# A change to a kernel

A Trainium2 kernel in raw Bass for eight cores. Each change is traced through the code before it is run; then its result is given, and at the end why.

## The inputs

From the reference program:

~~~python
kernel_name = 'mk_seq_postln_d1_jaxref_1024_321f17'
~~~

The reference program's inputs, by name, type and shape, before any split over the cores:

~~~text
L0_attn_hidden_states: float32 [8, 4096, 1024]
L0_attn_scaling: float32 [64]
L0_attn_qkv_w: float32 [1536, 1024]
L0_attn_qkv_b: float32 [1536]
L0_attn_o_w: float32 [1024, 1024]
L0_attn_o_b: float32 [1024]
L0_ffn_gate_w: float32 [1024, 8]
L0_ffn_gate_bias: float32 [8]
L0_ffn_w_gate: float32 [8, 1024, 512]
L0_ffn_w_up: float32 [8, 1024, 512]
L0_ffn_w_down: float32 [8, 512, 1024]
L0_ffn_sw_gate: float32 [1024, 1024]
L0_ffn_sw_up: float32 [1024, 1024]
L0_ffn_sw_down: float32 [1024, 1024]
~~~

## The kernel

This version passes the check below. Parts that the changes do not touch are left out, as marked.

~~~python
import math
import numpy as np
import concourse.bass as bass
import concourse.mybir as mybir
from concourse.bass_utils import run_bass_kernel_spmd
F32 = mybir.dt.float32
BF16 = mybir.dt.bfloat16
I32 = mybir.dt.int32
AF = mybir.ActivationFunctionType
ALU = mybir.AluOpType
AX = mybir.AxisListType
R_SOFTPLUS_0 = 1.442695041
NEG_C = -60.0
LN_EPS = 1e-5
ROUTED_SCALE = 2.5
RSQRT_SEED = 0x5F3759DF
S, D, H, KVH, DH = 4096, 1024, 16, 4, 64
E, I, SHI = 8, 512, 1024
QC = 512
NT = QC // 128
KT = S // 128
DI = D // 128
NQ = H // 2
N_QC = S // QC
NSUB = S // 128
IC = I // 128
SIC = SHI // 128
G = N_QC * NQ * KT
PER = NQ * KT
BT = 512
NBLK = 23
VW = KVH * 65
SIDE_FROM = 4
SIDE_RATE = 1.4
A_ORDER = [1, 2, 3, 4, 5, 6, 0, 7]
class Own:
    def __init__(self, nc, eng, name):
        self.eng = eng
        self.sem = nc.alloc_semaphore(name)
        self.n = 0
    def mark(self, instr):
        instr.then_inc(self.sem, 1)
        self.n += 1
        return self.n
    def settle(self):
        if self.n:
            self.eng.wait_ge(self.sem, self.n)
class Side:
    def __init__(self, post, query):
        self.post, self.query = post, query
        self.main = self.q = None
        self.within = False
        self.due = []
    def advance(self):
        if self.q is not None:
            if next(self.q):
                self.q = None
        elif self.due and not self.within:
            self.q = self.query(self.due.pop(0))
            next(self.q)
        elif self.main is not None:
            end = next(self.main, None)
            if end is None:
                self.main = None
            else:
                self.within = not end
    def group(self, n):
        rel = n % PER
        if n % KT == 8 and n // KT + 1 < G // KT:
            self.due.append(n // KT + 1)
        if rel == SIDE_FROM and n >= PER:
            assert self.main is None
            self.main = self.post(n // PER - 1)
        if rel >= SIDE_FROM:
            for _ in range(int((rel - SIDE_FROM + 1) * SIDE_RATE) - int((rel - SIDE_FROM) * SIDE_RATE)):
                self.advance()
    def last(self):
        assert self.main is None and not self.due
        self.main = self.post(N_QC - 1)
        while self.main is not None:
            self.advance()
class Tiles:
    def __init__(self):
        self.n = 0
    def next(self):
        self.n += 1
        return self.n - 1
def view(t, off, dims):
    a = t.ap()
    return bass.AP(a.tensor, off, [[a.ap[0][0], a.ap[0][1]]] + dims)
def build_program():
    nc = bass.Bass("TRN2", target_bir_lowering=False)
    sy, pe, vc, sc, gp = nc.sync, nc.tensor, nc.vector, nc.scalar, nc.gpsimd
    x_h = nc.dram_tensor("x", [S, D], F32, kind="ExternalInput").ap()
    wqkv_h = nc.dram_tensor("wqkv", [D, 1536], F32, kind="ExternalInput").ap()
    bqkv_h = nc.dram_tensor("bqkv", [1536], F32, kind="ExternalInput").ap()
    scal_h = nc.dram_tensor("scaling", [DH], F32, kind="ExternalInput").ap()
    wo_h = nc.dram_tensor("wo", [D, D], F32, kind="ExternalInput").ap()
    bo_h = nc.dram_tensor("bo", [D], F32, kind="ExternalInput").ap()
    wgate_h = nc.dram_tensor("wgate", [D, E], F32, kind="ExternalInput").ap()
    bgate_h = nc.dram_tensor("bgate", [E], F32, kind="ExternalInput").ap()
    wg_h = nc.dram_tensor("wg", [E, D, I], F32, kind="ExternalInput").ap()
    wu_h = nc.dram_tensor("wu", [E, D, I], F32, kind="ExternalInput").ap()
    wd_h = nc.dram_tensor("wd", [E, I, D], F32, kind="ExternalInput").ap()
    swg_h = nc.dram_tensor("swg", [D, SHI], F32, kind="ExternalInput").ap()
    swu_h = nc.dram_tensor("swu", [D, SHI], F32, kind="ExternalInput").ap()
    swd_h = nc.dram_tensor("swd", [SHI, D], F32, kind="ExternalInput").ap()
    out_h = nc.dram_tensor("out", [S, D], F32, kind="ExternalOutput").ap()
    xt_h = nc.dram_tensor("xt", [N_QC, 128, DI * QC], BF16, kind="Internal").ap()
    r_h = nc.dram_tensor("r2", [S, D], F32, kind="Internal").ap()
    xg_h = nc.dram_tensor("xg", [E * S, D], BF16, kind="Internal").ap()
    ewb_h = nc.dram_tensor("ewb", [E * 3 * 128, 4096], BF16, kind="Internal").ap()
    y_h = nc.dram_tensor("y", [NBLK * BT, D], F32, kind="Internal").ap()
    def sb(name, cols, dt):
        return nc.alloc_sbuf_tensor(name, [128, cols], dt)
    KTb = sb("KTb", 2 * S, BF16)
    V = sb("V", KT * VW, BF16)
    wq = sb("wq", DI * D, BF16)
    xq = sb("xq", DI * QC, BF16)
    QT = sb("QT", NQ * QC, BF16)
    P = sb("P", 4 * 2 * QC, BF16)
    attnT = sb("attnT", NT * D, BF16)
    aF = sb("aF", DI * QC, BF16)
    wo = sb("wo_b", DI * D, BF16)
    swg = sb("swg_b", DI * SHI, BF16)
    swu = sb("swu_b", DI * SHI, BF16)
    swd = sb("swd_b", SIC * D, BF16)
    r1 = sb("r1", NT * D, F32)
    x1b = sb("x1b", NT * D, BF16)
    hb = sb("hb", SIC * QC, BF16)
    th = sb("th", 2 * QC, F32)
    boB = sb("boB", D, F32)
    vbB = sb("vbB", KVH * DH, F32)
    wgb = sb("wgb", DI * E, BF16)
    identb = sb("identb", 128, BF16)
    trib = sb("trib", 128, BF16)
    onesb = sb("onesb", 128, BF16)
    zeros = sb("zeros", D, BF16)
    bgB = sb("bgB", E, F32)
    scal64 = nc.alloc_sbuf_tensor("scal64", [64, 4], F32)
    scale128 = sb("scale128", 1, F32)
    bq = sb("bq", 10, F32)
    beff = sb("beff", NQ, F32)
    low8 = sb("low8", 64, F32)
    inc8 = sb("inc8", 64, F32)
# ... lines 146 to 162 left out
    MK = sb("MK", NSUB * 16, F32)
    W = sb("W", NSUB * 2, F32)
    RW = sb("RW", NSUB * 2, F32)
    prod = sb("prod", 512, F32)
    den = sb("den", 4, F32)
    ridx = sb("ridx", NSUB * 2, I32)
    pidx = sb("pidx", NSUB * 2, I32)
    blk = sb("blk", 24 * 8, F32)
    blk2 = sb("blk2", 24 * 4, F32)
    bbx = sb("bbx", 16, F32)
    xidx = sb("xidx", 24, I32)
    widx = sb("widx", 72, I32)
    psS = nc.alloc_psum_tensor("psS", [128, 2048], F32)
    psO = nc.alloc_psum_tensor("psO", [128, 1024], F32)
    psX = nc.alloc_psum_tensor("psX", [128, 1024], F32)
    psXb = psX.bitcast(BF16)
    ewt = [[KTb[:, 0:4096], KTb[:, 4096:8192], V[:, 0:4096]], [wq[:, 0:4096], wq[:, 4096:8192], QT[:, 0:4096]]]
    xrow = [xq[:, 0:4096], V[:, 4096:8192]]
    xT = [P, aF]
    ystage = [swg.bitcast(F32), swu.bitcast(F32)]
    yrow = [swd.bitcast(F32), wo.bitcast(F32)]
    at32, xb32 = attnT.bitcast(F32), x1b.bitcast(F32)
    rrow = [r1[:, j * D:(j + 1) * D] for j in range(4)]
    rrow += [at32[:, 0:D], at32[:, D:2 * D], xb32[:, 0:D], xb32[:, D:2 * D]]
    NR = len(rrow)
    v_own = Own(nc, vc, "v_own")
    a_own = Own(nc, sc, "a_own")
    g_own = Own(nc, gp, "g_own")
    sem = nc.alloc_semaphore
    small_in = sem("small_in")
    masks = sem("masks_made")
    consts = sem("consts_made")
    sp_in, sp_out = sem("softplus_in"), sem("softplus_out")
    wkv_in, wq_in, wo_in, sw_in = sem("wkv_in"), sem("wq_in"), sem("wo_in"), sem("sw_in")
    xa_in = [sem(f"xa_in{s}") for s in range(4)]
    xa_cast = sem("xa_cast")
    x_done = sem("side_done")
    x_free = [sem(f"side_free{b}") for b in range(2)]
    kv_done = sem("kv_done")
    k_put, v_put = sem("k_put"), sem("v_put")
    xt_out = [sem(f"xt_out{i}") for i in range(2)]
    xq_in = sem("xq_in")
    scores, probs, pv, merged = sem("scores"), sem("probs"), sem("pv"), sem("merged")
    r1_in = [sem(f"r1_in{j}") for j in range(4)]
    r_out = [sem(f"r_out{j}") for j in range(4)]
    x1b_made = sem("x1b_made")
    th_made = sem("th_made")
    sel_made = sem("sel_made")
    rows_made = sem("rows_made")
    rows_out = sem("rows_out")
    blank = sem("rows_blank")
    ew_out = sem("ew_out")
    table = sem("table_made")
# ... lines 216 to 231 left out
    qtile = {}
    turned = {}
    downs = {}
    def bank(k):
        return psX[:, (k % 2) * 512:(k % 2 + 1) * 512]
    def bankb(k):
        return psXb[:, (k % 2) * 1024:(k % 2 + 1) * 1024]
    def seen(eng, k):
        eng.wait_ge(x_free[k % 2], k // 2 + 1)
    def tensor_program():
        tiles = Tiles()
        def take():
            k = tiles.next()
            if k >= 2:
                pe.wait_ge(x_free[k % 2], k // 2)
            return k
        pe.wait_ge(consts, 1)
        pe.wait_ge(wkv_in, 16)
        for i, c in enumerate(A_ORDER):
            buf = xq if i % 2 == 0 else aF
            for s in range(NT):
                k = take()
                pe.wait_ge(xa_cast, 4 * i + s + 1)
                for di in range(DI):
                    mm = pe.transpose(bankb(k)[:, di * 128:(di + 1) * 128],
                                      x1b[:, s * D + di * 128:s * D + (di + 1) * 128], identb[:])
                mm.then_inc(x_done, 1)
                turned["a", i, s] = k
            seen(pe, turned["a", i, 2])
            seen(pe, turned["a", i, 3])
            for kk in range(2):
                if i:
                    pe.wait_ge(k_put, 2 * (i - 1) + kk + 1)
                for di in range(DI):
                    mm = pe.matmul(psS[:, kk * 512:(kk + 1) * 512],
                                   hb[:, di * 512 + kk * 128:di * 512 + (kk + 1) * 128],
                                   buf[:, di * QC:(di + 1) * QC], start=(di == 0), stop=(di == DI - 1))
                mm.then_inc(kv_done, 1)
            for s in range(NT):
                if i and s % 2 == 0:
                    pe.wait_ge(v_put, 2 * (i - 1) + s // 2 + 1)
                for di in range(DI):
                    mm = pe.matmul(psS[:, 1024 + s * 256:1024 + (s + 1) * 256],
                                   buf[:, di * QC + s * 128:di * QC + (s + 1) * 128],
                                   hb[:, di * 512 + 256:(di + 1) * 512], start=(di == 0), stop=(di == DI - 1))
                if s % 2 == 1:
                    mm.then_inc(kv_done, 1)
        def pe_query(g):
            c, p = divmod(g, NQ)
            k = take()
            if p == 0 and c:
                pe.wait_ge(xq_in, 16 * c)
            for di in range(DI):
                mm = pe.matmul(bank(k), wq[:, di * D + p * 128:di * D + (p + 1) * 128],
                               xq[:, di * QC:(di + 1) * QC], start=(di == 0), stop=(di == DI - 1))
                if di < DI - 1:
                    yield False
# ... lines 289 to 291 left out
        def pe_post(c):
            pe.wait_ge(merged, NQ * (c + 1))
            tk = []
            for j in range(NT):
# ... lines 296 to 306 left out
            for j in range(NT):
                seen(pe, tk[j])
                for m in range(2):
                    k = take()
                    for di in range(DI):
                        mm = pe.matmul(bank(k), aF[:, di * QC + j * 128:di * QC + (j + 1) * 128],
                                       wo[:, di * D + m * 512:di * D + (m + 1) * 512],
                                       start=(di == 0), stop=(di == DI - 1))
# ... lines 315 to 335 left out
            for j in range(NT):
                seen(pe, tk[j])
                for di in range(DI):
                    mm = pe.matmul(bank(k)[:, j * E:(j + 1) * E], aF[:, di * QC + j * 128:di * QC + (j + 1) * 128],
                                   wgb[:, di * E:(di + 1) * E], start=(di == 0), stop=(di == DI - 1))
                if j < NT - 1:
# ... lines 342 to 345 left out
            for ic in range(SIC):
                for w in (swg, swu):
                    k = take()
                    for di in range(DI):
                        mm = pe.matmul(bank(k), w[:, di * SHI + ic * 128:di * SHI + (ic + 1) * 128],
                                       aF[:, di * QC:(di + 1) * QC], start=(di == 0), stop=(di == DI - 1))
                        if di < DI - 1:
                            yield False
# ... lines 354 to 370 left out
            for j in range(NT):
                for m in range(2):
                    k = take()
                    if j == 0 and m == 0:
                        seen(pe, hk[SIC - 2])
                    for ic in range(SIC):
# ... lines 377 to 385 left out
                    yield True
        pe.wait_ge(wq_in, 16)
        for _ in pe_query(0):
            pass
        pe.wait_ge(k_put, 2 * N_QC)
        pe.wait_ge(v_put, 2 * N_QC)
        side = Side(pe_post, pe_query)
        def pv_tile(m):
            g, kt = divmod(m, KT)
            slot = (m % 4) * 2 * QC
            for hd in range(2):
                gv = 2 * ((g % NQ) // 4) + hd
                for qt in range(NT):
                    mm = pe.matmul(psO[:, hd * 512 + qt * 65:hd * 512 + (qt + 1) * 65],
                                   P[:, slot + hd * QC + qt * 128:slot + hd * QC + (qt + 1) * 128],
                                   V[:, kt * VW + gv * 65:kt * VW + (gv + 1) * 65],
                                   start=(kt == 0 and qt == 0), stop=(kt == KT - 1), skip_group_check=True)
            return mm
        for n in range(G + 2):
            if n < G:
                g, kt = divmod(n, KT)
                p = g % NQ
                so = (n % 2) * 1024
                kc = (p // 4) * S + kt * 128
                if kt == 0:
                    seen(pe, qtile[g])
                if n >= 2:
                    pe.wait_ge(probs, n - 1)
                pe.matmul(psS[:, so:so + QC], KTb[0:64, kc:kc + 128], QT[0:64, p * QC:(p + 1) * QC],
                          start=True, stop=True, tile_position=(0, 0))
                pe.matmul(psS[:, so + QC:so + 2 * QC], KTb[64:128, kc:kc + 128], QT[64:128, p * QC:(p + 1) * QC],
                          start=True, stop=True, tile_position=(64, 0)).then_inc(scores, 1)
                side.group(n)
            else:
                pe.wait_ge(probs, n - 1)
            m = n - 2
            if m >= 0 and m % KT:
                if m % KT == 1:
                    if m // KT:
                        pe.wait_ge(merged, m // KT)
                    pv_tile(m - 1)
                mm = pv_tile(m)
                if m % KT == KT - 1:
                    mm.then_inc(pv, 1)
        side.last()
        def turn(b):
            pe.wait_ge(xr_in[b % 2], 16 * (b // 2 + 1))
            for j in range(NT):
                t = NT * b + j
                if t >= 2:
                    pe.wait_ge(xt_put[t % 2], t // 2)
                else:
                    seen(pe, tiles.n - 2 + (tiles.n + t) % 2)
                for di in range(DI):
                    mm = pe.transpose(bankb(t)[:, di * 128:(di + 1) * 128],
                                      xrow[b % 2][:, j * D + di * 128:j * D + (di + 1) * 128], identb[:])
                mm.then_inc(t_done, 1)
        turn(0)
        for b in range(NBLK):
# ... lines 445 to 447 left out
            for ic in range(IC):
                n = IC * b + ic
                for w, put, done in ((0, sg_made, g_done), (1, h_made, u_done)):
                    if n >= 2:
                        pe.wait_ge(put, n - 1)
                    for di in range(DI):
                        mm = pe.matmul(psS[:, (n % 2) * 1024 + w * 512:(n % 2) * 1024 + (w + 1) * 512],
                                       ewt[b % 2][w][:, di * I + ic * 128:di * I + (ic + 1) * 128],
                                       xT[b % 2][:, di * BT:(di + 1) * BT], start=(di == 0), stop=(di == DI - 1))
# ... lines 457 to 467 left out
                        h0 = (b % 2) * 2048 + ic * BT + j * 128
                        mm = pe.matmul(psO[:, m * 512:(m + 1) * 512], hb[:, h0:h0 + 128],
                                       ewt[b % 2][2][:, ic * D + m * 512:ic * D + (m + 1) * 512],
                                       start=(ic == 0), stop=(ic == IC - 1))
                    mm.then_inc(y_done, 1)
    def scalar_program():
        tiles = Tiles()
        sc.wait_ge(sp_in, 1)
        a_own.mark(sc.activation(scal64[:, 1:2], scal64[:, 1:2], AF.Exp, scale=-1.0))
        a_own.settle()
        sc.activation(scal64[:, 1:2], scal64[:, 1:2], AF.Ln, bias=1.0).then_inc(sp_out, 1)
        def keys(i, kk):
            c = A_ORDER[i]
            sc.wait_ge(kv_done, 4 * i + kk + 1)
            sc.activation(KTb[:, kk * S + c * QC:kk * S + (c + 1) * QC], psS[:, kk * 512:(kk + 1) * 512],
                          AF.Identity, bias=bq[:, NQ + kk:NQ + kk + 1]).then_inc(k_put, 1)
        for i in range(N_QC):
            buf = xq if i % 2 == 0 else aF
            if i >= 2:
                sc.wait_ge(kv_done, 4 * (i - 1))
                if A_ORDER[i - 2]:
                    sc.wait_ge(xt_out[i % 2], 16 * (i // 2))
            for s in range(NT):
                k = tiles.next()
                sc.wait_ge(x_done, k + 1)
                sc.copy(view(buf, s * 128, [[QC, DI], [1, 128]]),
                        view(psXb, (k % 2) * 1024, [[128, DI], [1, 128]])).then_inc(x_free[k % 2], 1)
                if i and s in (1, 3):
                    keys(i - 1, s // 2)
        keys(N_QC - 1, 0)
        keys(N_QC - 1, 1)
        def act_query(g):
            tiles.next()
            for _ in range(DI - 1):
                yield False
            yield True
        def act_post(c):
            for j in range(NT):
# ... lines 506 to 520 left out
            for _ in range(NT - 1):
                yield False
            sc.wait_ge(x_done, k + 1)
            sc.activation(st[:, 0:32], bank(k)[:, 0:32], AF.Tanh, scale=0.5).then_inc(x_free[k % 2], 1)
            yield True
            for ic in range(SIC):
                k = tiles.next()
                for _ in range(DI - 1):
                    yield False
                sc.wait_ge(x_done, k + 1)
                sc.activation(th[:, (ic % 2) * QC:(ic % 2 + 1) * QC], bank(k), AF.Tanh, scale=0.5).then_inc(th_made, 1)
                yield True
                tiles.next()
# ... lines 534 to 544 left out
        for _ in act_query(0):
            pass
        side = Side(act_post, act_query)
        for n in range(G):
            sc.wait_ge(scores, n + 1)
            sc.activation(P[:, (n % 4) * 2 * QC:(n % 4 + 1) * 2 * QC], psS[:, (n % 2) * 1024:(n % 2 + 1) * 1024],
                          AF.Exp, bias=NEG_C).then_inc(probs, 1)
            if n:
# ... lines 553 to 555 left out
        def turn_out(b):
            for j in (0, 2):
                t = NT * b + j
                sc.wait_ge(t_done, t + 1)
                sc.copy(view(xT[b % 2], j * 128, [[BT, DI], [1, 128]]),
                        view(psXb, 0, [[128, DI], [1, 128]])).then_inc(xt_put[0], 1)
        turn_out(0)
        for b in range(NBLK):
            for ic in range(IC):
                n = IC * b + ic
                sc.wait_ge(g_done, n + 1)
                if n >= 2:
                    sc.wait_ge(h_made, n - 1)
                sc.activation(th[:, (n % 2) * BT:(n % 2 + 1) * BT], psS[:, (n % 2) * 1024:(n % 2) * 1024 + 512],
                              AF.Silu).then_inc(sg_made, 1)
            if b + 1 < NBLK:
                turn_out(b + 1)
            for j in range(NT):
                n = 8 * b + 2 * j
                sc.wait_ge(y_done, n + 1)
                if b >= 2 and j == 0:
                    sc.wait_ge(y_out[b % 2], 64 * (b // 2))
                sc.copy(ystage[b % 2][:, j * D:j * D + 512], psO[:, 0:512]).then_inc(y_put[0], 1)
        for t in range(NSUB):
            if t % 4 == 0:
                sc.wait_ge(ln_made, t // 4 + 1)
            o = 60 + (t // 4 % 2) * 16
            sc.activation(rrow[t % NR], rrow[t % NR], AF.Identity, scale=lnt[:, o + t % 4:o + t % 4 + 1],
                          bias=lnt[:, o + 4 + t % 4:o + 5 + t % 4]).then_inc(o_made, 1)
    def vector_program():
        tiles = Tiles()
        def free(k, instr):
            instr.then_inc(x_free[k % 2], 1)
# ... lines 589 to 592 left out
        vc.memset(onesb[:], 1.0)
        vc.memset(zeros[:], 0.0)
        vc.memset(cnt[:], 0.0)
        vc.memset(view(V, 64, [[VW, KT], [65, KVH]]), 1.0).then_inc(masks, 1)
        vc.wait_ge(consts, 1)
        vc.wait_ge(small_in, 16 * 14)
        v_own.mark(vc.tensor_scalar_add(bgB[:], bgB[:], 0.5))
        v_own.mark(vc.tensor_scalar_mul(scal64[:, 1:2], scal64[:, 0:1], -1.0))
        v_own.settle()
        v_own.mark(vc.tensor_max(scal64[:, 1:2], scal64[:, 0:1], scal64[:, 1:2]))
        v_own.settle()
        vc.tensor_single_scalar(scal64[:, 2:3], scal64[:, 0:1], 0.0, ALU.max).then_inc(sp_in, 1)
        vc.wait_ge(sp_in, 1)
        def cast(i, s):
            vc.wait_ge(xa_in[s], 16 * (i + 1))
            if i:
                vc.wait_ge(x_done, 4 * (i - 1) + s + 1)
            vc.tensor_copy(x1b[:, s * D:(s + 1) * D], r1[:, s * D:(s + 1) * D]).then_inc(xa_cast, 1)
        def values(i, h):
            c = A_ORDER[i]
            vc.wait_ge(kv_done, 4 * i + 2 + h + 1)
            for s in (2 * h, 2 * h + 1):
                ins = vc.tensor_tensor(view(V, (4 * c + s) * VW, [[65, KVH], [1, DH]]),
                                       view(psS, 1024 + s * 256, [[DH, KVH], [1, DH]]),
                                       view(vbB, 0, [[DH, KVH], [1, DH]]), ALU.add)
            ins.then_inc(v_put, 1)
        for s in range(NT):
            cast(0, s)
        vc.wait_ge(sp_out, 1)
        v_own.mark(vc.tensor_add(scal64[:, 3:4], scal64[:, 2:3], scal64[:, 1:2]))
        v_own.settle()
        v_own.mark(vc.tensor_scalar_mul(scal64[:, 3:4], scal64[:, 3:4], R_SOFTPLUS_0 / math.sqrt(DH)))
        v_own.settle()
        v_own.mark(vc.tensor_copy(scale128[0:64, 0:1], scal64[:, 3:4]))
        v_own.mark(vc.tensor_copy(scale128[64:128, 0:1], scal64[:, 3:4]))
        v_own.settle()
        v_own.mark(vc.tensor_tensor(beff[:, 0:NQ], bq[:, 0:NQ], view(scale128, 0, [[0, NQ]]), ALU.mult))
        for i in range(1, N_QC):
            for s in range(NT):
                cast(i, s)
                if s in (1, 3):
                    values(i - 1, s // 2)
        values(N_QC - 1, 0)
        values(N_QC - 1, 1)
        for i in range(N_QC * NT):
            tiles.next()
        def dve_query(g):
            p = g % NQ
            k = tiles.next()
            for _ in range(DI - 1):
                yield False
            vc.wait_ge(x_done, k + 1)
            free(k, vc.tensor_scalar(QT[:, p * QC:(p + 1) * QC], bank(k), scale128[:, 0:1], beff[:, p:p + 1],
                                     ALU.mult, ALU.add))
            yield True
        def turn_out(k, j):
            vc.wait_ge(x_done, k + 1)
            free(k, vc.tensor_copy(view(aF, j * 128, [[QC, DI], [1, 128]]),
                                   view(psXb, (k % 2) * 1024, [[128, DI], [1, 128]])))
        MV, VA, RS, NM, TT = 48, 56, 60, 64, 68
# ... lines 653 to 669 left out
        def dve_post(c):
# ... lines 671 to 679 left out
            for j in range(NT):
                for m in range(2):
# ... lines 682 to 686 left out
                    free(k, vc.tensor_tensor(half, bank(k), half, ALU.add))
                    seen(vc, k)
                    v_own.mark(vc.bn_stats(lnt[:, 12 * j + 6 * m:12 * j + 6 * m + 6], half))
                    yield True
# ... lines 691 to 697 left out
            if c:
                vc.wait_ge(rows_out, 128 * c)
            for i in range(7):
                if i in (0, 2, 4, 6):
# ... lines 702 to 822 left out
        def dve_place(c, k):
# ... lines 824 to 839 left out
            vc.tensor_copy(ridx[:, 8 * c:8 * c + 8], RW[:, 8 * c:8 * c + 8]).then_inc(rows_made, 1)
            seen(vc, k)
            yield
            if c == N_QC - 1:
                gt = view(blk, 0, [[8, 8], [1, 8]])
                v_own.mark(vc.tensor_tensor(gt, view(cnt, 0, [[1, 8], [0, 8]]), view(half8, 0, [[0, 8], [1, 8]]),
# ... lines 846 to 864 left out
                yield
                v_own.mark(vc.tensor_single_scalar(eb, eb, float(E - 1), ALU.min))
                v_own.settle()
                v_own.mark(vc.tensor_tensor(ob, view(blk2, 0, [[1, 24], [0, 8]]), view(iota8, 0, [[0, 24], [1, 8]]),
# ... lines 869 to 880 left out
                v_own.settle()
                v_own.mark(vc.tensor_single_scalar(xi, xi, float(E * S // 4 - 1), ALU.min))
                v_own.mark(vc.tensor_scalar(eb, eb, 384.0, iotap[:, 0:1], ALU.mult, ALU.add))
                v_own.settle()
# ... lines 885 to 901 left out
        for _ in dve_query(0):
            pass
        side = Side(dve_post, dve_query)
        def merge(g):
            p = g % NQ
            vc.wait_ge(pv, g + 1)
            v_own.mark(vc.reciprocal(view(mrgR, 0, [[4, 2], [1, 4]]), view(psO, 64, [[512, 2], [65, 4]])))
            v_own.settle()
            vc.tensor_tensor(view(attnT, p * 128, [[64, 2], [D, 4], [1, 64]]),
                             view(psO, 0, [[512, 2], [65, 4], [1, 64]]),
                             view(mrgR, 0, [[4, 2], [1, 4], [0, 64]]), ALU.mult).then_inc(merged, 1)
            vc.wait_ge(merged, g + 1)
        vc.wait_ge(xt_out[1], 16 * 4)
        for n in range(G):
            if n % KT == 2 and n > 2:
                merge(n // KT - 1)
            side.group(n)
        merge(G // KT - 1)
        side.last()
        def turn_out2(b):
            for j in (1, 3):
                t = NT * b + j
                vc.wait_ge(t_done, t + 1)
                vc.tensor_copy(view(xT[b % 2], j * 128, [[BT, DI], [1, 128]]),
                               view(psXb, 1024, [[128, DI], [1, 128]])).then_inc(xt_put[1], 1)
        turn_out2(0)
        for b in range(NBLK):
            for ic in range(IC):
# ... lines 930 to 932 left out
                vc.tensor_tensor(hb[:, (b % 2) * 2048 + ic * BT:(b % 2) * 2048 + (ic + 1) * BT],
                                 th[:, (n % 2) * BT:(n % 2 + 1) * BT],
                                 psS[:, (n % 2) * 1024 + 512:(n % 2) * 1024 + 1024], ALU.mult).then_inc(h_made, 1)
            if b + 1 < NBLK:
                turn_out2(b + 1)
            for j in range(NT):
                n = 8 * b + 2 * j + 1
                vc.wait_ge(y_done, n + 1)
                if b >= 2 and j == 0:
                    vc.wait_ge(y_out[b % 2], 64 * (b // 2))
                vc.tensor_copy(ystage[b % 2][:, j * D + 512:(j + 1) * D], psO[:, 512:1024]).then_inc(y_put[1], 1)
# ... lines 944 to 967 left out
    def gpsimd_program():
        def rounded(dst, src, cols):
            return gp.dma_start(dst.ap().rearrange("p (c i) -> p c i", i=cols),
                                src.rearrange("(c p) i -> p c i", p=128))
# ... lines 972 to 977 left out
        gp.iota(iotap[:], pattern=[[0, 1]], base=0, channel_multiplier=1, allow_small_or_imprecise_dtypes=True)
        gp.wait_ge(masks, 1)
        gp.affine_select(out=trib[:], in_=trib[:], compare_op=ALU.is_gt, fill=0.0, base=0,
                         pattern=[[1, 128]], channel_multiplier=-1)
        gp.affine_select(out=low8[:], in_=low8[:], compare_op=ALU.is_gt, fill=0.0, base=0,
                         pattern=[[1, 8], [-1, 8]], channel_multiplier=0)
        gp.affine_select(out=inc8[:], in_=inc8[:], compare_op=ALU.is_ge, fill=0.0, base=0,
                         pattern=[[1, 8], [-1, 8]], channel_multiplier=0)
        gp.affine_select(out=low4[:], in_=low4[:], compare_op=ALU.is_gt, fill=0.0, base=0,
                         pattern=[[1, 4], [-1, 4]], channel_multiplier=0)
        g_own.mark(gp.memset(identb[:], 0.0))
        g_own.settle()
        gp.affine_select(out=identb[:], in_=identb[:], compare_op=ALU.not_equal, fill=1.0, base=0,
                         pattern=[[-1, 128]], channel_multiplier=1).then_inc(consts, 1)
        rounded(wq, wqkv_h[:, 0:1024], D).then_inc(wq_in, 16)
        gp.wait_ge(wq_in, 16)
        rounded(wo, wo_h, D).then_inc(wo_in, 16)
        rounded(wgb, wgate_h, E).then_inc(sw_in, 16)
        rounded(swg, swg_h, SHI).then_inc(sw_in, 16)
        rounded(swu, swu_h, SHI).then_inc(sw_in, 16)
        rounded(swd, swd_h, D).then_inc(sw_in, 16)
        def expert_rounded(e, m):
            src = (wg_h[e], wu_h[e], wd_h[e])[m]
            cols = I if m < 2 else D
            r = (e * 3 + m) * 128
            gp.dma_start(ewb_h[r:r + 128, :].rearrange("p (c i) -> p c i", i=cols),
                         src.rearrange("(c p) i -> p c i", p=128)).then_inc(ew_out, 16)
        for c in range(N_QC):
            if c < N_QC - 1:
                gp.wait_ge(merged, NQ * c + 4)
                for i in range(4 * c, min(4 * c + 4, 24)):
                    expert_rounded(i // 3, i % 3)
            gp.wait_ge(rows_made, c + 1)
            gp.wait_ge(blank, 16 * E * (c + 1))
            for j in range(NT):
                for k in range(2):
                    i = (NT * c + j) * 2 + k
                    gp.indirect_dma_start(xg_h[:, :], bass.IndirectOffsetOnAxis(ap=ridx[:, i:i + 1], axis=0),
                                          x1b[:, j * D:(j + 1) * D], None).then_inc(rows_out, 16)
        xg4 = xg_h.rearrange("(r a) d -> r (a d)", a=4)
        gp.wait_ge(table, 1)
        gp.wait_ge(ew_out, 16 * 24)
        def rows(b):
            if b == 0:
                gp.wait_ge(rows_out, 128 * N_QC)
            if b >= 2:
                gp.wait_ge(t_done, NT * (b - 1))
            gp.indirect_dma_start(xrow[b % 2], None, xg4,
                                  bass.IndirectOffsetOnAxis(ap=xidx[:, b:b + 1], axis=0)).then_inc(xr_in[b % 2], 16)
        def weights(b, m, s):
            gp.indirect_dma_start(ewt[b % 2][m], None, ewb_h[:, :],
                                  bass.IndirectOffsetOnAxis(ap=widx[:, 3 * b + m:3 * b + m + 1], axis=0)).then_inc(s, 16)
        for b in range(NBLK):
            if b < 2:
# ... lines 1032 to 1034 left out
                rows(b)
            else:
                rows(b)
                gp.wait_ge(u_done, IC * (b - 1))
# ... lines 1039 to 1047 left out
                gp.wait_ge(s_made, t - 3)
            for k in range(2):
                gp.indirect_dma_start(yrow[k][:, (t % 4) * D:(t % 4 + 1) * D], None, y_h[:, :],
                                      bass.IndirectOffsetOnAxis(ap=pidx[:, 2 * t + k:2 * t + k + 1], axis=0),
                                      ).then_inc(yr_in[t % 4], 16)
    def sync_program():
        sy.dma_start(scal64[:, 0:1], scal_h.rearrange("(d a) -> d a", a=1)).then_inc(small_in, 16)
        for c in range(10):
            sy.dma_start(bq[:, c:c + 1], bqkv_h[c * 128:(c + 1) * 128].rearrange("(p a) -> p a", a=1),
                         allow_slow_non_contiguous=True).then_inc(small_in, 16)
        for dst, src, n in ((boB, bo_h, D), (vbB, bqkv_h[1280:1536], KVH * DH), (bgB, bgate_h, E)):
            sy.dma_start(dst[:, 0:n], bass.AP(src.tensor, src.offset, [[0, 128], [1, n]])).then_inc(small_in, 16)
        def turned_out(i):
            c = A_ORDER[i]
            if c:
                seen(sy, turned["a", i, 2])
                seen(sy, turned["a", i, 3])
                buf = xq if i % 2 == 0 else aF
                sy.dma_start(xt_h[c], buf[:, :]).then_inc(xt_out[i % 2], 16)
        for i, c in enumerate(A_ORDER):
            for s in range(NT):
                if i:
                    sy.wait_ge(xa_cast, 4 * (i - 1) + s + 1)
                row = c * QC + s * 128
                sy.dma_start(r1[:, s * D:(s + 1) * D], x_h[row:row + 128, :]).then_inc(xa_in[s], 16)
            if i >= 1:
                turned_out(i - 1)
        turned_out(N_QC - 1)
        def residual(c):
            for j in range(NT):
                if c:
                    sy.wait_ge(r_out[j], 16 * c)
                else:
                    sy.wait_ge(xa_cast, 4 * N_QC)
                row = c * QC + j * 128
                sy.dma_start(r1[:, j * D:(j + 1) * D], x_h[row:row + 128, :]).then_inc(r1_in[j], 16)
        def result(c):
            for j in range(NT):
                seen(sy, downs[c, j, 0])
                seen(sy, downs[c, j, 1])
                row = c * QC + j * 128
                sy.dma_start(r_h[row:row + 128, :], r1[:, j * D:(j + 1) * D]).then_inc(r_out[j], 16)
        def blank_rows(c):
            if c:
                sy.wait_ge(rows_out, 128 * c)
            else:
                sy.wait_ge(masks, 1)
            for e in range(E):
                row = e * S + c * QC
                sy.dma_start(xg_h[row:row + QC, :].rearrange("(p a) d -> p a d", a=4),
                             view(zeros, 0, [[0, 4], [1, D]])).then_inc(blank, 16)
        residual(0)
        blank_rows(0)
        for c in range(N_QC):
            if c + 1 < N_QC:
                sy.wait_ge(x_done, qtile[NQ * c + NQ - 1] + 1)
                if c == 0:
                    sy.wait_ge(xt_out[0], 16 * 3)
                    sy.wait_ge(xt_out[1], 16 * 4)
                sy.dma_start(xq[:, :], xt_h[c + 1]).then_inc(xq_in, 16)
            if c:
                result(c - 1)
                residual(c)
                blank_rows(c)
        result(N_QC - 1)
        def rload(t):
            if t < NR:
                for j in range(4):
                    sy.wait_ge(r_out[j], 16 * N_QC)
                if t >= 6:
                    sy.wait_ge(rows_out, 128 * N_QC)
            else:
                sy.wait_ge(o_out[t % NR], 16 * (t // NR))
            sy.dma_start(rrow[t % NR], r_h[t * 128:(t + 1) * 128, :]).then_inc(rr_in[t % NR], 16)
        for t in range(NR):
            rload(t)
# ... lines 1124 to 1129 left out
        for t in range(NSUB):
            sy.wait_ge(o_made, t + 1)
            sy.dma_start(out_h[t * 128:(t + 1) * 128, :], rrow[t % NR]).then_inc(o_out[t % NR], 16)
            if t >= 2 and t - 2 + NR < NSUB:
                rload(t - 2 + NR)
        for i in range(NR):
# ... lines 1136 to 1143 left out
def _head_perm():
    rep = H // KVH
    qperm = []
    for p in range(H // 2):
        e = 2 * (p // rep) * rep + p % rep
        qperm += [e, e + rep]
    rows = []
    for h in qperm:
        rows += list(range(DH * h, DH * h + DH))
    return np.array(rows)
def make_inputs(kw, b):
# ... lines 1155 to 1167 left out
    d["wd"] = np.ascontiguousarray(kw["L0_ffn_w_down"])
    d["swg"] = np.ascontiguousarray(kw["L0_ffn_sw_gate"])
    d["swu"] = np.ascontiguousarray(kw["L0_ffn_sw_up"])
    d["swd"] = np.ascontiguousarray(kw["L0_ffn_sw_down"])
    return {k: np.ascontiguousarray(v).astype(np.float32) for k, v in d.items()}
def kernel(**inputs):
    nc = build_program()
    in_maps = [make_inputs(inputs, i) for i in range(8)]
    res = run_bass_kernel_spmd(nc, in_maps, core_ids=list(range(8)))
    out = np.stack([res.results[i]["out"] for i in range(8)], axis=0)
    return out.astype(np.float32)
~~~

## The check

Each version is built for the chip and then run in the instruction-level simulator with its race detector on. The run must end, and the outputs must be finite and agree with the reference within bounds. A version can fail by a data race, a semaphore race, a deadlock, NaN or inf, wrong values, a read of memory that it has not written, or a refusal by the build. The simulator fills memory that was never written with NaN and refuses most reads of bytes that still belong to an earlier tile. The race detector takes semaphore waits and drains, with what follows from them, as order. Queue order serves between TensorE's matmuls and transposes, except in the row-tile case below; on another engine it does not order a compute instruction's write after an earlier compute instruction's read, whatever the distance. It also counts as data races, when nothing orders them, two engines on one PSUM bank and 32-partition quadrant, reads included; two matmuls from different row tiles of one tiling mode into one bank and quadrant; and two Pool instructions in which different Q7 cores both read or both write the same 16 partitions, the cores being counted from each operand's start partition. A wait on an engine's compute instruction covers its earlier compute instructions. Most reads of SBUF or PSUM bytes last written under another tensor's name are refused, padding included.

## Change 1, to the kernel above

~~~diff
--- before.py
+++ after.py
@@ -32,7 +32,6 @@
 VW = KVH * 65
 SIDE_FROM = 4
 SIDE_RATE = 1.4
-A_ORDER = [1, 2, 3, 4, 5, 6, 0, 7]
 class Own:
     def __init__(self, nc, eng, name):
         self.eng = eng
@@ -176,6 +175,8 @@
     psO = nc.alloc_psum_tensor("psO", [128, 1024], F32)
     psX = nc.alloc_psum_tensor("psX", [128, 1024], F32)
     psXb = psX.bitcast(BF16)
+    xhome = [xq] + [w for w in (swg, swu, swd) for _ in range(2)] + [aF]
+    xhome = [(t, DI * QC * (1 - c % 2) if 0 < c < N_QC - 1 else 0) for c, t in enumerate(xhome)]
     ewt = [[KTb[:, 0:4096], KTb[:, 4096:8192], V[:, 0:4096]], [wq[:, 0:4096], wq[:, 4096:8192], QT[:, 0:4096]]]
     xrow = [xq[:, 0:4096], V[:, 4096:8192]]
     xT = [P, aF]
@@ -200,7 +201,7 @@
     x_free = [sem(f"side_free{b}") for b in range(2)]
     kv_done = sem("kv_done")
     k_put, v_put = sem("k_put"), sem("v_put")
-    xt_out = [sem(f"xt_out{i}") for i in range(2)]
+    xt_out = sem("xt_out")
     xq_in = sem("xq_in")
     scores, probs, pv, merged = sem("scores"), sem("probs"), sem("pv"), sem("merged")
     r1_in = [sem(f"r1_in{j}") for j in range(4)]
@@ -247,8 +248,8 @@
             return k
         pe.wait_ge(consts, 1)
         pe.wait_ge(wkv_in, 16)
-        for i, c in enumerate(A_ORDER):
-            buf = xq if i % 2 == 0 else aF
+        for i in range(N_QC):
+            buf, b0 = xhome[i]
             for s in range(NT):
                 k = take()
                 pe.wait_ge(xa_cast, 4 * i + s + 1)
@@ -265,14 +266,14 @@
                 for di in range(DI):
                     mm = pe.matmul(psS[:, kk * 512:(kk + 1) * 512],
                                    hb[:, di * 512 + kk * 128:di * 512 + (kk + 1) * 128],
-                                   buf[:, di * QC:(di + 1) * QC], start=(di == 0), stop=(di == DI - 1))
+                                   buf[:, b0 + di * QC:b0 + (di + 1) * QC], start=(di == 0), stop=(di == DI - 1))
                 mm.then_inc(kv_done, 1)
             for s in range(NT):
                 if i and s % 2 == 0:
                     pe.wait_ge(v_put, 2 * (i - 1) + s // 2 + 1)
                 for di in range(DI):
                     mm = pe.matmul(psS[:, 1024 + s * 256:1024 + (s + 1) * 256],
-                                   buf[:, di * QC + s * 128:di * QC + (s + 1) * 128],
+                                   buf[:, b0 + di * QC + s * 128:b0 + di * QC + (s + 1) * 128],
                                    hb[:, di * 512 + 256:(di + 1) * 512], start=(di == 0), stop=(di == DI - 1))
                 if s % 2 == 1:
                     mm.then_inc(kv_done, 1)
@@ -477,20 +478,15 @@
         a_own.settle()
         sc.activation(scal64[:, 1:2], scal64[:, 1:2], AF.Ln, bias=1.0).then_inc(sp_out, 1)
         def keys(i, kk):
-            c = A_ORDER[i]
             sc.wait_ge(kv_done, 4 * i + kk + 1)
-            sc.activation(KTb[:, kk * S + c * QC:kk * S + (c + 1) * QC], psS[:, kk * 512:(kk + 1) * 512],
+            sc.activation(KTb[:, kk * S + i * QC:kk * S + (i + 1) * QC], psS[:, kk * 512:(kk + 1) * 512],
                           AF.Identity, bias=bq[:, NQ + kk:NQ + kk + 1]).then_inc(k_put, 1)
         for i in range(N_QC):
-            buf = xq if i % 2 == 0 else aF
-            if i >= 2:
-                sc.wait_ge(kv_done, 4 * (i - 1))
-                if A_ORDER[i - 2]:
-                    sc.wait_ge(xt_out[i % 2], 16 * (i // 2))
+            buf, b0 = xhome[i]
             for s in range(NT):
                 k = tiles.next()
                 sc.wait_ge(x_done, k + 1)
-                sc.copy(view(buf, s * 128, [[QC, DI], [1, 128]]),
+                sc.copy(view(buf, b0 + s * 128, [[QC, DI], [1, 128]]),
                         view(psXb, (k % 2) * 1024, [[128, DI], [1, 128]])).then_inc(x_free[k % 2], 1)
                 if i and s in (1, 3):
                     keys(i - 1, s // 2)
@@ -609,10 +605,9 @@
                 vc.wait_ge(x_done, 4 * (i - 1) + s + 1)
             vc.tensor_copy(x1b[:, s * D:(s + 1) * D], r1[:, s * D:(s + 1) * D]).then_inc(xa_cast, 1)
         def values(i, h):
-            c = A_ORDER[i]
             vc.wait_ge(kv_done, 4 * i + 2 + h + 1)
             for s in (2 * h, 2 * h + 1):
-                ins = vc.tensor_tensor(view(V, (4 * c + s) * VW, [[65, KVH], [1, DH]]),
+                ins = vc.tensor_tensor(view(V, (4 * i + s) * VW, [[65, KVH], [1, DH]]),
                                        view(psS, 1024 + s * 256, [[DH, KVH], [1, DH]]),
                                        view(vbB, 0, [[DH, KVH], [1, DH]]), ALU.add)
             ins.then_inc(v_put, 1)
@@ -911,7 +906,7 @@
                              view(psO, 0, [[512, 2], [65, 4], [1, 64]]),
                              view(mrgR, 0, [[4, 2], [1, 4], [0, 64]]), ALU.mult).then_inc(merged, 1)
             vc.wait_ge(merged, g + 1)
-        vc.wait_ge(xt_out[1], 16 * 4)
+        vc.wait_ge(xt_out, 16 * (N_QC - 1))
         for n in range(G):
             if n % KT == 2 and n > 2:
                 merge(n // KT - 1)
@@ -989,9 +984,12 @@
         g_own.settle()
         gp.affine_select(out=identb[:], in_=identb[:], compare_op=ALU.not_equal, fill=1.0, base=0,
                          pattern=[[-1, 128]], channel_multiplier=1).then_inc(consts, 1)
+        gp.wait_ge(xa_cast, 12)
         rounded(wq, wqkv_h[:, 0:1024], D).then_inc(wq_in, 16)
-        gp.wait_ge(wq_in, 16)
+        gp.wait_ge(xa_cast, 4 * N_QC)
         rounded(wo, wo_h, D).then_inc(wo_in, 16)
+        gp.wait_ge(xt_out, 16 * (N_QC - 1))
+        gp.wait_ge(v_put, 2 * N_QC)
         rounded(wgb, wgate_h, E).then_inc(sw_in, 16)
         rounded(swg, swg_h, SHI).then_inc(sw_in, 16)
         rounded(swu, swu_h, SHI).then_inc(sw_in, 16)
@@ -1002,10 +1000,18 @@
             r = (e * 3 + m) * 128
             gp.dma_start(ewb_h[r:r + 128, :].rearrange("p (c i) -> p c i", i=cols),
                          src.rearrange("(c p) i -> p c i", p=128)).then_inc(ew_out, 16)
+        def blank_rows(c, e):
+            row = e * S + c * QC
+            gp.dma_start(xg_h[row:row + QC, :].rearrange("(p a) d -> p a d", a=4),
+                         view(zeros, 0, [[0, 4], [1, D]])).then_inc(blank, 16)
         for c in range(N_QC):
-            if c < N_QC - 1:
-                gp.wait_ge(merged, NQ * c + 4)
-                for i in range(4 * c, min(4 * c + 4, 24)):
+            if c:
+                gp.wait_ge(rows_out, 128 * c)
+            for e in range(E):
+                gp.wait_ge(merged, NQ * c + 4 + 6 * e // 7 if c else e + 1)
+                blank_rows(c, e)
+                if 1 <= c <= 6 and e % 2 == 1:
+                    i = 4 * (c - 1) + e // 2
                     expert_rounded(i // 3, i % 3)
             gp.wait_ge(rows_made, c + 1)
             gp.wait_ge(blank, 16 * E * (c + 1))
@@ -1057,28 +1063,22 @@
                          allow_slow_non_contiguous=True).then_inc(small_in, 16)
         for dst, src, n in ((boB, bo_h, D), (vbB, bqkv_h[1280:1536], KVH * DH), (bgB, bgate_h, E)):
             sy.dma_start(dst[:, 0:n], bass.AP(src.tensor, src.offset, [[0, 128], [1, n]])).then_inc(small_in, 16)
-        def turned_out(i):
-            c = A_ORDER[i]
-            if c:
-                seen(sy, turned["a", i, 2])
-                seen(sy, turned["a", i, 3])
-                buf = xq if i % 2 == 0 else aF
-                sy.dma_start(xt_h[c], buf[:, :]).then_inc(xt_out[i % 2], 16)
-        for i, c in enumerate(A_ORDER):
+        for c in range(N_QC):
             for s in range(NT):
-                if i:
-                    sy.wait_ge(xa_cast, 4 * (i - 1) + s + 1)
+                if c:
+                    sy.wait_ge(xa_cast, 4 * (c - 1) + s + 1)
                 row = c * QC + s * 128
                 sy.dma_start(r1[:, s * D:(s + 1) * D], x_h[row:row + 128, :]).then_inc(xa_in[s], 16)
-            if i >= 1:
-                turned_out(i - 1)
-        turned_out(N_QC - 1)
+        sy.wait_ge(xa_cast, 4 * N_QC)
+        for c in range(1, N_QC):
+            seen(sy, turned["a", c, 2])
+            seen(sy, turned["a", c, 3])
+            buf, b0 = xhome[c]
+            sy.dma_start(xt_h[c], buf[:, b0:b0 + DI * QC]).then_inc(xt_out, 16)
         def residual(c):
             for j in range(NT):
                 if c:
                     sy.wait_ge(r_out[j], 16 * c)
-                else:
-                    sy.wait_ge(xa_cast, 4 * N_QC)
                 row = c * QC + j * 128
                 sy.dma_start(r1[:, j * D:(j + 1) * D], x_h[row:row + 128, :]).then_inc(r1_in[j], 16)
         def result(c):
@@ -1087,28 +1087,16 @@
                 seen(sy, downs[c, j, 1])
                 row = c * QC + j * 128
                 sy.dma_start(r_h[row:row + 128, :], r1[:, j * D:(j + 1) * D]).then_inc(r_out[j], 16)
-        def blank_rows(c):
-            if c:
-                sy.wait_ge(rows_out, 128 * c)
-            else:
-                sy.wait_ge(masks, 1)
-            for e in range(E):
-                row = e * S + c * QC
-                sy.dma_start(xg_h[row:row + QC, :].rearrange("(p a) d -> p a d", a=4),
-                             view(zeros, 0, [[0, 4], [1, D]])).then_inc(blank, 16)
         residual(0)
-        blank_rows(0)
         for c in range(N_QC):
             if c + 1 < N_QC:
                 sy.wait_ge(x_done, qtile[NQ * c + NQ - 1] + 1)
                 if c == 0:
-                    sy.wait_ge(xt_out[0], 16 * 3)
-                    sy.wait_ge(xt_out[1], 16 * 4)
+                    sy.wait_ge(xt_out, 16 * (N_QC - 1))
                 sy.dma_start(xq[:, :], xt_h[c + 1]).then_inc(xq_in, 16)
             if c:
                 result(c - 1)
                 residual(c)
-                blank_rows(c)
         result(N_QC - 1)
         def rload(t):
             if t < NR:
~~~

### Trace

**Step 1, the hunks in order.**
- `A_ORDER` is removed, so phase A runs chunks 0..7 in natural order.
- `xhome` is added: a (tensor, column offset) pair per chunk over xq, swg, swu, swd and aF.
- `xt_out` becomes one semaphore instead of two.
- `tensor_program`: K and V matmuls read `buf` at `b0`.
- `scalar_program`: copies go to `buf` at `b0`; the reuse waits on `kv_done` and `xt_out` go; `keys` indexes KTb by i.
- `vector_program`: `values` indexes V by i; the wait before the attention loop becomes `xt_out` at 112.
- `gpsimd_program`: new waits on `xa_cast`, `xt_out` and `v_put` around the weight loads; the `wq_in` wait goes; `blank_rows` moves here with new `merged` waits; expert casts are spread over c = 1..6.
- `sync_program`: xt stores move after the x loads; blanking is dropped; `residual(0)` loses its `xa_cast` wait.

**Step 2, the home slots.** With DI*QC = 4096, the list is [xq, swg, swg, swu, swu, swd, swd, aF]. Offsets use `1 - c % 2` for c = 1..6: c=1 swg 0, c=2 swg 4096, c=3 swu 0, c=4 swu 4096, c=5 swd 0, c=6 swd 4096; c=0 and c=7 get 0. Each sw tensor has 8192 columns and xq and aF 4096, so every slice fits and no two chunks overlap. No reuse within phase A means the two deleted scalar waits have nothing left to guard.

**Step 3, readers of the homes.** Does the PE read a slice before ScalarE fills it? Before the K matmuls stand `seen(pe, turned["a", i, 2])` and `seen(pe, turned["a", i, 3])`. For i=0 these wait for `x_free[0]` and `x_free[1]` at 2; for i=4, k=18 and 19, at 10; for i=7, k=30 and 31, at 16. ScalarE makes the copies, and a wait on one covers its earlier ones. The reads use the same tensor names as the writes. Closed by those two lines.

**Step 4, the xt stores.** The sync queue waits for `xa_cast` 32, then per c for the same two `x_free` counts, and stores `buf[:, b0:b0 + DI * QC]`. Seven stores of 16 give 112. Every printed wait is for `16 * (N_QC - 1)` = 112, the full total, so no partial count of mixed DMAs is taken for a particular store. This is the hazard the Trainium skill's DMA page warns about when DMAs in flight share a semaphore; only the full sum is used here.

**Step 5, overwriting the homes.** Can the swg, swu, swd loads land on chunk data still in use? Ahead of them are `gp.wait_ge(xt_out, 16 * (N_QC - 1))` and `gp.wait_ge(v_put, 2 * N_QC)`. v_put at 16 follows the last `kv_done`, hence all PE reads of chunks 1..6; xt_out follows the store reads and ScalarE's writes. The aF rewrite by VectorE stands behind `vc.wait_ge(xt_out, ...)` and the `x_done` of later transposes. The xq reload waits for the last query of the chunk, which is later on the PE than the K/V reads of chunk 0. All three hold.

**Step 6, does the weight gating stall?** `gp.wait_ge(xa_cast, 12)` needs casts of chunks 0..2, which need sync loads, PE transposes, `consts` (incremented just earlier on this queue) and wkv. PE asks for `wq_in` only after phase A. `xa_cast` 32 and `v_put` 16 likewise need nothing from wq or wo. The removed `gp.wait_ge(wq_in, 16)` separated DMAs into different tensors. The wkv load is in left-out lines 972 to 977, before these. No cycle.

**Step 7, residual(0).** The r1 rewrite used to wait for `xa_cast` 32; sync now passes `sy.wait_ge(xa_cast, 4 * N_QC)` before the stores, earlier on the same queue, so the casts' reads are done before the issue.

**Step 8, the moved blanking.** The DMA reads `zeros`; VectorE's memset of it precedes the V memset that increments `masks`, and gpsimd already passed `gp.wait_ge(masks, 1)`. Scatters of c-1 are ordered before blanks of c by `gp.wait_ge(rows_out, 128 * c)`: 8 scatters × 16 = 128 per chunk. Blank counts: 8 × 16 = 128 per chunk against `16 * E * (c + 1)`. Expert indices: c=1 gives 0..3, c=6 gives 20..23, 24 in all, agreeing with `ew_out` at 384.

**Step 9, the `merged` waits.** The line is `gp.wait_ge(merged, NQ * c + 4 + 6 * e // 7 if c else e + 1)`. It parses as (8c + 4 + (6e)//7) when c is nonzero, else e + 1. For e = 0..7, (6e)//7 is 0, 0, 1, 2, 3, 4, 5, 6.
- c=0: 1..8.
- c=1: 12, 12, 13, 14, 15, 16, 17, 18.
- c=6: 52 up to 58.
- c=7: 60, 60, 61, 62, 63, 64, 65, 66.

How high does `merged` go? The visible increment is in `merge(g)`, one each, followed by `vc.wait_ge(merged, g + 1)`. Calls: `merge(n // KT - 1)` when n % 32 == 2 and n > 2, so n = 34 up to 2018 with G = 2048, giving g = 0..62; then `merge(G // KT - 1)` is g = 63. The total is 64. `pe_post` agrees: `pe.wait_ge(merged, NQ * (c + 1))` is 64 at c = 7.

**Step 10, does anything raise it past 64?** The old code waited only for c < 7, at most 8·6 + 4 = 52. An extra increment in left-out lines would upset the reading g + 1 as "merge g finished", and no printed line adds one. So at c=7, e=6 gpsimd waits for 65 and stays there.

**Step 11, consequences and earlier chunks.** For c = 1..6 the wait reaches at most 58, two merges into the next chunk, and `dve_post(c)` needs `rows_out` 128·c only during chunk c+1, by which time 8(c-1) + 10 = 8c + 2 is reached. Those pass. After the stuck wait, the scatters of chunk 7 never issue, `rows_out` stops at 896, `rows(0)` wants 1024, `xr_in` stays at 0, and PE waits in `turn(0)`. Sync waits for `rows_out` 1024 in `rload(6)`. The run cannot end.

**Step 12, weighing.** The home slots, stores, weight loads and blanking order all hold in the printed lines. The one fault is the count: 65 and 66 against a semaphore that ends at 64, certain on every schedule. The forecast is a hang in the last chunk on the gpsimd queue.

Verdict before the run: it deadlocks (chance of passing: 3 in 100).

### Result

The version deadlocked.

~~~text
DeadlockException: Deadlock detected!
simulate(): machine quiescent with 5 timeline(s) still parked — deadlock:
  Core 0: PL is stuck at I-39676 (EventSemaphore, just before kernel.py:1005): merged (Sem128) is 64 and must be >= 65. Everything found on this core that adds to it has run; DVE I-38015 (TensorTensor, kernel.py:905) is the last in program order.
  Core 0: ACT is stuck at I-35302 (EventSemaphore, just before kernel.py:556): turn_done (Sem152) is 0 and must be >= 1. PE I-27435 (Matmult, kernel.py:441) would add 1, but comes 9 instructions after I-27426, where PE is stuck; 91 more instructions would add to it.
  Core 0: PE is stuck at I-27426 (EventSemaphore, just before kernel.py:441): xr_in0 (Sem150) is 0 and must be >= 16. PL I-39708 (DMACopy, kernel.py:1031) would add 16, but comes 32 instructions after I-39676, where PL is stuck; 11 more instructions would add to it.
  Core 0: DVE is stuck at I-38269 (EventSemaphore, just before kernel.py:920): turn_done (Sem152) is 0 and must be >= 2. PE I-27435 (Matmult, kernel.py:441) would add 1, but comes 9 instructions after I-27426, where PE is stuck; 91 more instructions would add to it.
  Core 0: SP is stuck at I-40408 (EventSemaphore, just before kernel.py:1109): rows_out (Sem141) is 896 and must be >= 1024. PL I-39683 (DMACopy, kernel.py:1021) would add 16, but comes 7 instructions after I-39676, where PL is stuck; 7 more instructions would add to it.
~~~

## Trying a fix

Step 9 of the trace found this fault. PL, just before kernel.py:1005, asks `merged` for 65, which is c=7, e=6; the 64 it holds is the whole total. ACT, PE, DVE and SP are all downstream of PL. The target needs a cap at `G // KT`, which leaves chunks 0 to 6 alone.

~~~diff
--- before.py
+++ after.py
@@ -1009,5 +1009,5 @@
                 gp.wait_ge(rows_out, 128 * c)
             for e in range(E):
-                gp.wait_ge(merged, NQ * c + 4 + 6 * e // 7 if c else e + 1)
+                gp.wait_ge(merged, min(NQ * c + 4 + 6 * e // 7, G // KT) if c else e + 1)
                 blank_rows(c, e)
                 if 1 <= c <= 6 and e % 2 == 1:
~~~

Chunk 7 now waits for 60, 60, 61, 62, 63, 64, 64, 64, all reached once `merge(63)` has run. `dve_post(7)` needs only `rows_out` 896, from the scatters of chunks 0 to 6, so no cycle arises. Counts of `blank`, `rows_out` and `ew_out` stay as they were. The remaining risk is a race in the last phase that the hang hid, perhaps through left-out lines; the printed orderings leave little room for one. Chance of passing: 91 in 100.

The patched version passed the check.

The pass confirms that the capped wait ends and that nothing the hang hid fails the check; the patched version was not run on a chip. It cures the fault: the last chunk's thresholds no longer exceed the number of merges. Chunks 1 to 6 keep theirs. The last three blanks of chunk 7 now share one threshold, so that chunk loses the spread of its final two. The printed lines show no other place to mend.

## Why change 1 failed

A wait for at least a count can end only if the program raises the semaphore that far. The rule comes from the code's arithmetic and the message. Before the change Pool waited on `merged` only under `if c < N_QC - 1`, at most for 8 × 6 + 4 = 52, and blanking in `sync_program` had no such wait. A chip would hang too (not run); the Trainium skill's page on debugging hangs lists unsatisfiable semaphore waits as a usual cause.

The trace in hindsight. The forecast was right, and by the true cause. Steps 9 and 10 decided it, and step 11's chain matches the parked engines. The result settles step 10's doubt about an unseen extra increment: the message says that everything found that adds to `merged` has run. Step 6 placed the wkv load in left-out lines, a guess; every engine got past phase A, so the stall that it examined did not occur. The patched version passed, so the home slots and store counts of steps 2 to 5 drew no objection from the check.

To carry over. When a change spreads work by raising semaphore thresholds with the loop index, compute the largest threshold on the last trip and compare it with the total number of increments; an offset that reaches into the next chunk has no next chunk at the end.
